# A change to a kernel

A Trainium2 kernel in Tile. Each change is traced through the code before it is run; then its result is given, and at the end why.

## The inputs

From the reference program:

~~~python
kernel_name = 'mk_sandwich_d1_jaxref_r8_e9f66d'
~~~

The reference program's inputs, by name, type and shape:

~~~text
L0_attn_x: float32 [1, 2048, 256]
L0_attn_wq_codes: float32 [256, 2048]
L0_attn_wq_scales: float32 [8, 2048]
L0_attn_bq: float32 [2048]
L0_attn_wk_codes: float32 [256, 2048]
L0_attn_wk_scales: float32 [8, 2048]
L0_attn_bk: float32 [2048]
L0_attn_wv_codes: float32 [256, 2048]
L0_attn_wv_scales: float32 [8, 2048]
L0_attn_bv: float32 [2048]
L0_attn_wo_codes: float32 [2048, 256]
L0_attn_wo_scales: float32 [64, 256]
L0_attn_bo: float32 [256]
L0_ffn_Wr: float32 [256, 8]
L0_ffn_Wg: float32 [8, 256, 176]
L0_ffn_Wu: float32 [8, 256, 176]
L0_ffn_Wd: float32 [8, 176, 256]
~~~

## The kernel

This version passes the check below.

~~~python
from contextlib import ExitStack
import concourse.bass as bass
import concourse.tile as tile
from concourse import bass_isa, mybir
from concourse.masks import make_identity
from concourse._compat import with_exitstack
F32 = mybir.dt.float32
F32R = mybir.dt.float32r
BF = mybir.dt.bfloat16
HP = mybir.dt.float16
I32 = mybir.dt.int32
U32 = mybir.dt.uint32
AF = mybir.ActivationFunctionType
ALU = mybir.AluOpType
AX = mybir.AxisListType
PSUM = bass.MemoryType.PSUM
DRAM = bass.MemoryType.DRAM
S = 2048
D = 256
NH = 16
F = NH * 128
NT = S // 128
E = 8
I = 176
EI = E * I
NCH = EI // 128
EPS = 1e-5
ISQ = 1.0 / 128.0 ** 0.5
XS = 1024.0
PS = 16384.0
@with_exitstack
def sandwich(
    ctx: ExitStack,
    tc: tile.TileContext,
    x: bass.AP,
    wq_codes: bass.AP,
    wq_scales: bass.AP,
    bq: bass.AP,
    wk_codes: bass.AP,
    wk_scales: bass.AP,
    bk: bass.AP,
    wv_codes: bass.AP,
    wv_scales: bass.AP,
    bv: bass.AP,
    wo_codes: bass.AP,
    wo_scales: bass.AP,
    bo: bass.AP,
    wr: bass.AP,
    wg: bass.AP,
    wu: bass.AP,
    wd: bass.AP,
    sel: bass.AP,
    out: bass.AP,
):
    nc = tc.nc
    const = ctx.enter_context(tc.tile_pool(name="const", bufs=1))
    dram = ctx.enter_context(tc.tile_pool(name="dram", bufs=1, space=DRAM))
    ot_d = [dram.tile([128, NH, 2, 512], HP, name=f"ot_d{b}") for b in range(4)]
    nhalf = const.tile([128, 4], F32)
    nc.gpsimd.memset(nhalf, -0.5)
    bqT = const.tile([128, NH], F32)
    bkT = const.tile([128, NH], F32)
    sig = const.tile([128, 4], F32)
    def rstd_of(mv, n, pool):
        v = pool.tile([128, n], F32, name="ln_v")
        nc.vector.tensor_scalar(v, mv[:, :, 1], EPS, None, ALU.add)
        r = pool.tile([128, n], F32, name="ln_r")
        nc.gpsimd.tensor_tensor(r, v, nhalf[:, :n], ALU.pow)
        return r
    small = ctx.enter_context(tc.tile_pool(name="small", bufs=4))
    attn_ctx = ExitStack()
    xpool = attn_ctx.enter_context(tc.tile_pool(name="xT", bufs=1))
    xnT = xpool.tile([128, NT, 4, 128], HP)
    wpool = attn_ctx.enter_context(tc.tile_pool(name="w", bufs=2))
    stage = attn_ctx.enter_context(tc.tile_pool(name="stage", bufs=1))
    def load_w(g, which, stage):
        codes, scales = {
            "q": (wq_codes, wq_scales),
            "k": (wk_codes, wk_scales),
            "v": (wv_codes, wv_scales),
        }[which]
        cols = bass.ts(g, 512)
        sc = stage.tile([128, 2, 512], F32, name="st_s")
        sv = scales.rearrange("(kc b) n -> b kc n", b=4)
        for b in range(4):
            nc.gpsimd.dma_start(
                out=sc[32 * b : 32 * b + 32],
                in_=sv[b : b + 1, :, cols].to_broadcast([32, 2, 512]),
            )
        cd = stage.tile([128, 2, 512], F32, name="st_c")
        nc.gpsimd.dma_start(
            out=cd, in_=codes.rearrange("(kc p) n -> p kc n", p=128)[:, :, cols]
        )
        if which == "v":
            nc.gpsimd.tensor_scalar(sc, sc, sig[:, 1:2], 1.0, ALU.mult, ALU.mult)
        else:
            nc.gpsimd.tensor_scalar(sc, sc, 1.0 / XS, 1.0, ALU.mult, ALU.mult)
        w = wpool.tile([128, 2, 512], BF, name="w" + which)
        nc.gpsimd.tensor_tensor(w, cd, sc, ALU.mult)
        return w
    W = {}
    def get_w(g, pool):
        if g < NH // 4 and g not in W:
            W[g] = {w: load_w(g, w, pool) for w in ("k", "q", "v")}
    psS = attn_ctx.enter_context(tc.tile_pool(name="psS", bufs=3, space=PSUM))
    psA = attn_ctx.enter_context(tc.tile_pool(name="psA", bufs=1, space=PSUM))
    kqv = attn_ctx.enter_context(tc.tile_pool(name="kqv", bufs=2))
    soft = attn_ctx.enter_context(tc.tile_pool(name="soft", bufs=2))
    with tc.tile_pool(name="start", bufs=2) as st:
        smax = st.tile([128, 128], F32, bufs=1)
        nc.scalar.dma_start(
            out=smax, in_=wv_scales.rearrange("b (c n) -> (b c) n", n=128)
        )
        xv = x.rearrange("b (c t p) d -> p (b c) t d", p=128, t=4)
        xts = []
        for c in range(4):
            xt = st.tile([128, 4, D], F32, name="xt")
            nc.sync.dma_start(out=xt, in_=xv[:, c])
            xts.append(xt)
            if c == 0:
                nc.scalar.dma_start(out=bqT, in_=bq.rearrange("(h p) -> p h", p=128))
                nc.scalar.dma_start(out=bkT, in_=bk.rearrange("(h p) -> p h", p=128))
                sm = st.tile([128, 4], F32, bufs=1)
                nc.vector.tensor_reduce(sm[:, 0:1], smax, AX.X, ALU.max)
                nc.vector.tensor_scalar(sm[:, 1:2], sm[:, 0:1], 1e-30, None, ALU.max)
                nc.gpsimd.partition_all_reduce(
                    sm[:, 2:3], sm[:, 1:2], 128, bass_isa.ReduceOp.max
                )
                nc.vector.tensor_scalar(
                    sm.bitcast(I32)[:, 3:4],
                    sm.bitcast(I32)[:, 2:3],
                    0x7F800000,
                    None,
                    ALU.bitwise_and,
                )
                nc.vector.tensor_scalar(
                    sig[:, 2:3], sm[:, 3:4], 0.125, None, ALU.mult
                )
                nc.vector.reciprocal(sig[:, 0:1], sig[:, 2:3])
                nc.vector.tensor_scalar(
                    sig[:, 1:2], sig[:, 0:1], 1.0 / XS, None, ALU.mult
                )
            mv = st.tile([128, 4, 2], F32, name="mv")
            for t in range(4):
                bs = st.tile([128, 6], F32, name="bs", bufs=4)
                nc.vector.bn_stats(bs, xt[:, t, :])
                nc.vector.bn_aggr(mv[:, t, :], bs)
            r = rstd_of(mv, 4, st)
            r2 = st.tile([128, 4], F32, name="r2")
            nc.vector.tensor_scalar(r2, r, XS, None, ALU.mult)
            xn = st.tile([128, 4, D], F32, name="xn")
            for t in range(4):
                nc.vector.tensor_scalar(
                    xn[:, t, :], xt[:, t, :], mv[:, t, 0:1], r2[:, t : t + 1],
                    ALU.subtract, ALU.mult,
                )
            xhl = st.tile([128, 4, 2, D], HP, name="xhl")
            nc.scalar.copy(xhl[:, :, 0, :], xn)
            nc.vector.tensor_tensor(xhl[:, :, 1, :], xn, xhl[:, :, 0, :], ALU.subtract)
            nc.sync.dma_start_transpose(
                out=xnT[:, 4 * c : 4 * c + 4].rearrange("p t j q -> p (t j) q"),
                in_=xhl.rearrange("p t l d -> p (t l d)"),
            )
        get_w(0, st)
    pt = attn_ctx.enter_context(tc.tile_pool(name="pt", bufs=2))
    K = {}
    Q = {}
    V = {}
    def proj_qk(which, h, b):
        w = W[h // 4][which]
        bias = (bqT if which == "q" else bkT)[:, h : h + 1]
        ps = psA.tile([128, 512], F32, name="pj")
        col = bass.ts(h % 4, 128)
        n = 0
        for kc in range(2):
            for hl in range(2):
                nc.tensor.matmul(
                    ps, w[:, kc, col], xnT[:, 4 * b : 4 * b + 4, hl * 2 + kc, :],
                    start=(n == 0), stop=(n == 3),
                )
                n += 1
        t = kqv.tile([128, 2, 512], F32R, name=which + "T", bufs=8 if which == "k" else 2)
        nc.scalar.activation(t[:, 0, :], ps, AF.Identity, bias=bias)
        nc.vector.scalar_tensor_tensor(
            t[:, 1, :], ps, bias, t[:, 0, :].bitcast(F32), ALU.add, ALU.subtract
        )
        (Q if which == "q" else K)[(h, b)] = t
    def proj_v(p, t0, n):
        w = W[p // 2]["v"]
        col = bass.ts(p % 2, 256)
        ps = psA.tile([128, 512], F32, name="pj")
        for j in range(n):
            i = 0
            for kc in range(2):
                for hl in range(2):
                    nc.tensor.matmul(
                        ps[:, bass.ts(j, 256)], xnT[:, t0 + j, hl * 2 + kc, :],
                        w[:, kc, col], start=(i == 0), stop=(i == 3),
                    )
                    i += 1
        if t0 % 4 == 0:
            V[(p, t0 // 4)] = kqv.tile([128, 2, 4, 256], HP, name="v", bufs=7)
        v = V[(p, t0 // 4)]
        sl = slice(t0 % 4, t0 % 4 + n)
        psv = ps[:, : n * 256].rearrange("p (t d) -> p t d", d=256)
        nc.scalar.copy(v[:, 0, sl, :], psv)
        nc.vector.tensor_tensor(v[:, 1, sl, :], psv, v[:, 0, sl, :], ALU.subtract)
    PT = {}
    def scores_half(h, t, half, m):
        q = Q[(h, t // 4)]
        qc = bass.ts(t % 4, 128)
        s = psS.tile([128, 2, 512], F32, name="s")
        for j in range(2):
            k = K[(h, 2 * half + j)]
            nc.tensor.matmul(s[:, j, :], q[:, 0, qc], k[:, 0, :], start=True, stop=False)
            nc.tensor.matmul(s[:, j, :], q[:, 0, qc], k[:, 1, :], start=False, stop=False)
        for j in range(2):
            k = K[(h, 2 * half + j)]
            nc.tensor.matmul(s[:, j, :], q[:, 1, qc], k[:, 0, :], start=False, stop=True)
        nc.vector.tensor_reduce(
            m[:, half : half + 1], s.rearrange("p a b -> p (a b)"), AX.X, ALU.max
        )
        return s
    def negmax(m):
        nc.vector.tensor_scalar(
            m[:, 2:3], m[:, 0:1], m[:, 1:2], -ISQ, ALU.max, ALU.mult
        )
    def softmax(h, t, ss, m):
        p = soft.tile([128, S], F32, name="p")
        for half in range(2):
            nc.scalar.activation(
                p[:, bass.ts(half, 1024)], ss[half].rearrange("p a b -> p (a b)"),
                AF.Exp, bias=m[:, 2:3], scale=ISQ, accum_out=m[:, 3 + half : 4 + half],
            )
        return p
    def high_part(h, t, m, p):
        nc.vector.tensor_scalar(
            m[:, 5:6], m[:, 3:4], m[:, 4:5], 1.0 / PS, ALU.add, ALU.mult
        )
        nc.vector.reciprocal(m[:, 6:7], m[:, 5:6])
        hl = soft.tile([128, 2, S], HP, name="hl")
        nc.scalar.activation(hl[:, 0, :], p, AF.Copy, scale=m[:, 6:7])
        if t % 4 == 0:
            PT[(h, t // 4)] = pt.tile([128, 4, 32, 128], HP, name="pt")
        nc.sync.dma_start_transpose(
            out=PT[(h, t // 4)][:, t % 4, 0:16, :], in_=hl[:, 0, :]
        )
        return hl
    def low_part(h, t, m, p, hl, half):
        c = bass.ts(half, 1024)
        nc.vector.scalar_tensor_tensor(
            hl[:, 1, c], p[:, c], m[:, 6:7], hl[:, 0, c], ALU.mult, ALU.subtract
        )
        if half == 1:
            nc.sync.dma_start_transpose(
                out=PT[(h, t // 4)][:, t % 4, 16:32, :], in_=hl[:, 1, :]
            )
    pvps = {}
    def pv_part(h, b, c0, c1):
        d = PT[(h, b)]
        if c0 == 0:
            pvps[(h, b)] = psA.tile([128, 512], F32, name="pv")
        ps = pvps[(h, b)]
        dc = bass.ts(h % 2, 128)
        for c in range(c0, c1):
            v = V[(h // 2, c // 4)]
            vh, vl = v[:, 0, c % 4, dc], v[:, 1, c % 4, dc]
            nc.tensor.matmul(ps, vh, d[:, :, c, :], start=(c == 0), stop=False)
            nc.tensor.matmul(ps, vh, d[:, :, 16 + c, :], start=False, stop=False)
            nc.tensor.matmul(ps, vl, d[:, :, c, :], start=False, stop=(c == 15))
        if c1 == 16:
            o = soft.tile([128, 2, 512], HP, name="o")
            nc.scalar.activation(o[:, 0, :], ps, AF.Copy, scale=1.0 / PS)
            nc.vector.scalar_tensor_tensor(
                o[:, 1, :], ps, 1.0 / PS, o[:, 0, :], ALU.mult, ALU.subtract
            )
            nc.gpsimd.dma_start(out=ot_d[b][:, h], in_=o)
    proj_qk("q", 0, 0)
    for b in range(4):
        proj_qk("k", 0, b)
    for u in range(2):
        proj_v(0, 2 * u, 2)
    FILL = {0: ("q", 0, 1), 2: ("k", 1, 0), 4: ("q", 0, 2), 6: ("k", 1, 1),
            8: ("q", 0, 3), 10: ("k", 1, 2), 12: ("q", 1, 0), 14: ("k", 1, 3)}
    LAG = 6
    NS = NH * NT
    prev = None
    for g in range(NS + LAG + 4):
        h, t = divmod(g, NT)
        pvb, pvq = divmod(g - LAG, 4)
        pvh, pvb = divmod(pvb, 4)
        do_pv = 0 <= g - LAG < NS
        ss = []
        if g < NS:
            m = small.tile([128, 8], F32, name="m")
            for half in range(2):
                ss.append(scores_half(h, t, half, m))
        if do_pv:
            pv_part(pvh, pvb, 4 * pvq, 4 * pvq + 4)
        if g < NS:
            negmax(m)
        if prev is not None:
            low_part(*prev, 0)
        if g < NS:
            p = softmax(h, t, ss, m)
            if t in FILL:
                kind, dh, b = FILL[t]
                if h + dh < NH:
                    proj_qk(kind, h + dh, b)
            if h == 0 and t < 6:
                proj_v(0, 4 + 2 * t, 2)
            elif h % 2 == 0 and t in (3, 5, 7, 8) and h > 0:
                proj_v(h // 2, 12 + (3, 5, 7, 8).index(t), 1)
            elif h % 2 == 0 and t in (9, 11, 13, 15) and h + 2 < NH:
                proj_v(h // 2 + 1, (t - 9) // 2, 1)
            elif h % 2 == 1 and t % 2 == 1 and h + 1 < NH:
                proj_v((h + 1) // 2, 4 + t // 2, 1)
        cur = None
        if g < NS:
            cur = (h, t, m, p, high_part(h, t, m, p))
        if prev is not None:
            low_part(*prev, 1)
        prev = cur
        if g < NS:
            if t == 8 and h % 4 == 0:
                get_w(h // 4 + 1, stage)
    attn_ctx.close()
    tw = ctx.enter_context(tc.tile_pool(name="tw", bufs=1))
    ident = tw.tile([128, 128], F32)
    make_identity(nc, ident)
    ident_h = tw.tile([128, 128], HP)
    nc.vector.tensor_copy(ident_h, ident)
    iota8 = tw.tile([128, 8], F32)
    nc.gpsimd.iota(iota8, [[1, 8]], base=0, channel_multiplier=0,
                   allow_small_or_imprecise_dtypes=True)
    crow = tw.tile([128, D], F32)
    wo = tw.tile([128, NH, D], BF)
    gw = tw.tile([128, 2, 2, EI], F32R)
    uw = tw.tile([128, 2, 2, EI], F32R)
    dw = tw.tile([128, 2, NCH, D], F32R)
    rw = tw.tile([128, 2, 2, E], F32R)
    selt = tw.tile([16, EI], HP)
    x1 = tw.tile([128, NT, D], F32)
    nc.scalar.dma_start(out=selt, in_=sel)
    p_gu = ctx.enter_context(tc.tile_pool(name="p_gu", bufs=2, space=PSUM))
    p_c = ctx.enter_context(tc.tile_pool(name="p_c", bufs=1, space=PSUM))
    p_d = ctx.enter_context(tc.tile_pool(name="p_d", bufs=1, space=PSUM))
    p_t = ctx.enter_context(tc.tile_pool(name="p_t", bufs=1, space=PSUM))
    with tc.tile_pool(name="tw0", bufs=1) as t0:
        scb = t0.tile([128, NH, D], F32)
        cdo = t0.tile([128, NH, D], F32)
        so = wo_scales.rearrange("(h b) n -> b h n", b=4)
        for b in range(4):
            nc.scalar.dma_start(
                out=scb[32 * b : 32 * b + 32],
                in_=so[b : b + 1].to_broadcast([32, NH, D]),
            )
        nc.sync.dma_start(out=cdo, in_=wo_codes.rearrange("(h p) n -> p h n", p=128))
        for hh in range(4):
            sl = slice(4 * hh, 4 * hh + 4)
            nc.vector.tensor_tensor(wo[:, sl], cdo[:, sl], scb[:, sl], ALU.mult)
        bvT = t0.tile([128, NH], F32)
        nc.scalar.dma_start(out=bvT, in_=bv.rearrange("(h p) -> p h", p=128))
        bob = t0.tile([128, D], F32)
        nc.scalar.dma_start(out=bob, in_=bo.partition_broadcast(128))
        bv3 = t0.tile([128, NH, 3], BF)
        res = t0.tile([128, 2, NH], F32)
        nc.vector.tensor_copy(bv3[:, :, 0], bvT)
        nc.vector.tensor_tensor(res[:, 0], bvT, bv3[:, :, 0], ALU.subtract)
        nc.vector.tensor_copy(bv3[:, :, 1], res[:, 0])
        nc.vector.tensor_tensor(res[:, 1], res[:, 0], bv3[:, :, 1], ALU.subtract)
        nc.vector.tensor_copy(bv3[:, :, 2], res[:, 1])
        pb = p_t.tile([128, 512], F32, name="tp")
        for h in range(NH):
            nc.tensor.matmul(
                pb[:3, :D], bv3[:, h, :], wo[:, h, :], start=(h == 0), stop=(h == NH - 1)
            )
        b3 = t0.tile([3, D], F32)
        nc.vector.tensor_copy(b3, pb[:3, :D])
        one3 = t0.tile([3, 128], F32)
        nc.gpsimd.memset(one3, 1.0)
        pb2 = p_t.tile([128, 512], F32, name="tp")
        nc.tensor.matmul(pb2[:, :D], one3, b3, start=True, stop=True)
        nc.vector.tensor_tensor(crow, pb2[:, :D], bob, ALU.add)
    with tc.tile_pool(name="tw1", bufs=1) as t1:
        for src, dst in ((wg, gw), (wu, uw)):
            stg = t1.tile([128, 2, EI], F32, name="stg")
            for kc in range(2):
                nc.scalar.dma_start(
                    out=stg[:, kc].rearrange("p (e i) -> p e i", e=E),
                    in_=src.rearrange("e (kc p) i -> kc p e i", p=128)[kc],
                )
                nc.scalar.copy(dst[:, 0, kc], stg[:, kc])
                nc.vector.tensor_tensor(
                    dst[:, 1, kc], stg[:, kc], dst[:, 0, kc].bitcast(F32), ALU.subtract
                )
        stg = t1.tile([128, NCH, D], F32, name="stg")
        nc.scalar.dma_start(
            out=stg, in_=wd.rearrange("e i d -> (e i) d").rearrange("(c p) d -> p c d", p=128)
        )
        nc.scalar.copy(dw[:, 0], stg)
        nc.vector.tensor_tensor(dw[:, 1], stg, dw[:, 0].bitcast(F32), ALU.subtract)
        rst = t1.tile([128, 2, E], F32)
        nc.scalar.dma_start(out=rst, in_=wr.rearrange("(kc p) e -> p kc e", p=128))
        nc.vector.tensor_copy(rw[:, 0], rst)
        nc.vector.tensor_tensor(rw[:, 1], rst, rw[:, 0].bitcast(F32), ALU.subtract)
    tp = ctx.enter_context(tc.tile_pool(name="tp", bufs=2))
    hpool = ctx.enter_context(tc.tile_pool(name="hp", bufs=3))
    XT = {}
    CT = {}
    def out_proj(b):
        oin = []
        for j in range(4):
            oi = tp.tile([128, 4, 2, 512], HP, name="oi", bufs=4)
            nc.sync.dma_start(out=oi, in_=ot_d[b][:, 4 * j : 4 * j + 4])
            oin.append(oi)
        xt = tp.tile([128, 4, D], F32, name="xt")
        nc.sync.dma_start(
            out=xt, in_=x.rearrange("b (c t p) d -> p (b c) t d", p=128, t=4)[:, b]
        )
        at = tp.tile([128, 4, D], F32, name="at", bufs=1)
        mv = tp.tile([128, 4, 2], F32, name="mv")
        for t in range(4):
            ps = p_t.tile([128, 512], F32, name="tp")
            n = 0
            for h in range(NH):
                for hl in range(2):
                    nc.tensor.matmul(
                        ps[:, :D], oin[h // 4][:, h % 4, hl, bass.ts(t, 128)], wo[:, h, :],
                        start=(n == 0), stop=(n == 2 * NH - 1),
                    )
                    n += 1
            nc.vector.scalar_tensor_tensor(
                at[:, t, :], ps[:, :D], sig[:, 2:3], crow, ALU.mult, ALU.add
            )
            bs = tp.tile([128, 6], F32, name="bs", bufs=4)
            nc.vector.bn_stats(bs, at[:, t, :])
            nc.vector.bn_aggr(mv[:, t, :], bs)
        r = rstd_of(mv, 4, tp)
        mv2 = tp.tile([128, 4, 2], F32, name="mv2")
        for t in range(4):
            x1t = x1[:, 4 * b + t, :]
            nc.vector.tensor_scalar(
                at[:, t, :], at[:, t, :], mv[:, t, 0:1], r[:, t : t + 1],
                ALU.subtract, ALU.mult,
            )
            nc.vector.tensor_tensor(x1t, at[:, t, :], xt[:, t, :], ALU.add)
            bs = tp.tile([128, 6], F32, name="bs", bufs=4)
            nc.vector.bn_stats(bs, x1t)
            nc.vector.bn_aggr(mv2[:, t, :], bs)
        r2 = rstd_of(mv2, 4, tp)
        xn = tp.tile([128, 4, D], F32, name="xn2", bufs=1)
        xT = tp.tile([128, 2, 2, 512], F32R, name="xT")
        for t in range(4):
            nc.vector.tensor_scalar(
                xn[:, t, :], x1[:, 4 * b + t, :], mv2[:, t, 0:1], r2[:, t : t + 1],
                ALU.subtract, ALU.mult,
            )
        for kc in range(2):
            ps = p_t.tile([128, 512], F32, name="tp")
            for t in range(4):
                nc.tensor.transpose(ps[:, bass.ts(t, 128)], xn[:, t, bass.ts(kc, 128)], ident)
            nc.scalar.copy(xT[:, 0, kc], ps)
            nc.vector.tensor_tensor(
                xT[:, 1, kc], ps, xT[:, 0, kc].bitcast(F32), ALU.subtract
            )
        XT[b] = xT
        ps = p_t.tile([128, 512], F32, name="tp")
        for t in range(4):
            n = 0
            tc_ = bass.ts(t, 128)
            for kc in range(2):
                for a, w in ((0, 0), (0, 1), (1, 0)):
                    nc.tensor.matmul(
                        ps[:, 8 * t : 8 * t + 8], xT[:, a, kc, tc_], rw[:, w, kc, :],
                        start=(n == 0), stop=(n == 5),
                    )
                    n += 1
        lg = tp.tile([128, 4, 8], F32, name="lg")
        nc.vector.tensor_copy(lg, ps[:, :32].rearrange("p (t e) -> p t e", e=8))
        mx = tp.tile([128, 4, 8], F32, name="mx")
        ix = tp.tile([128, 4, 8], U32, name="ix")
        for t in range(4):
            nc.vector.max(mx[:, t, :], lg[:, t, :])
            nc.vector.max_index(ix[:, t, :], mx[:, t, :], lg[:, t, :])
        ixf = tp.tile([128, 4, 2], F32, name="ixf")
        nc.vector.tensor_copy(ixf, ix[:, :, 0:2])
        w12 = tp.tile([128, 4, 2], F32, name="w12")
        d12 = tp.tile([128, 4, 2], F32, name="d12")
        nc.vector.tensor_tensor(d12[:, :, 0], mx[:, :, 0], mx[:, :, 1], ALU.subtract)
        nc.vector.tensor_tensor(d12[:, :, 1], mx[:, :, 1], mx[:, :, 0], ALU.subtract)
        nc.scalar.activation(w12, d12, AF.Sigmoid)
        cw = tp.tile([128, 4, 2, 8], F32, name="cw")
        chl = tp.tile([128, 4, 16], HP, name="chl")
        for t in range(4):
            for j in range(2):
                nc.vector.tensor_scalar(
                    cw[:, t, j, :], iota8, ixf[:, t, j : j + 1], w12[:, t, j : j + 1],
                    ALU.is_equal, ALU.mult,
                )
        c32 = tp.tile([128, 4, 8], F32, name="c32")
        nc.vector.tensor_tensor(c32, cw[:, :, 0, :], cw[:, :, 1, :], ALU.add)
        nc.vector.tensor_scalar(c32, c32, 4096.0, None, ALU.mult)
        nc.vector.tensor_copy(chl[:, :, 0:8], c32)
        nc.vector.tensor_tensor(chl[:, :, 8:16], c32, chl[:, :, 0:8], ALU.subtract)
        pc = p_t.tile([16, 512], HP, name="tp")
        for t in range(4):
            nc.tensor.transpose(pc[:, bass.ts(t, 128)], chl[:, t, :], ident_h)
        cT = tp.tile([16, 512], HP, name="cT")
        nc.vector.tensor_copy(cT, pc)
        CT[b] = cT
    def ffn(b, mid):
        xT, cT = XT[b], CT[b]
        dps = p_d.tile([128, 4, D], F32, name="dps")
        hs = {}
        def down(c):
            hh = hs.pop(c)
            for t in range(4):
                tc_ = bass.ts(t, 128)
                nc.tensor.matmul(dps[:, t, :], hh[:, 0, tc_], dw[:, 0, c], start=(c == 0 and t % 2 == 0), stop=False)
                nc.tensor.matmul(dps[:, t, :], hh[:, 0, tc_], dw[:, 1, c], start=False, stop=False)
                nc.tensor.matmul(dps[:, t, :], hh[:, 1, tc_], dw[:, 0, c], start=False, stop=(c == NCH - 1 and t % 2 == 1))
        for c in range(NCH):
            cs = bass.ts(c, 128)
            pss = []
            for nm, w in (("g", gw), ("u", uw)):
                ps = p_gu.tile([128, 512], F32, name=nm)
                n = 0
                for kc in range(2):
                    for a, wl in ((0, 0), (1, 0), (0, 1)):
                        nc.tensor.matmul(
                            ps, w[:, wl, kc, cs], xT[:, a, kc, :],
                            start=(n == 0), stop=(n == 5),
                        )
                        n += 1
                pss.append(ps)
            pc = p_c.tile([128, 512], F32, name="c")
            nc.tensor.matmul(pc, selt[:, cs], cT, start=True, stop=True)
            sg = hpool.tile([128, 512], F32, name="sg")
            nc.scalar.activation(sg, pss[0], AF.Sigmoid)
            cu = hpool.tile([128, 512], F32, name="cu")
            nc.scalar.copy(cu, pc)
            nc.vector.tensor_tensor(sg, sg, pss[0], ALU.mult)
            nc.vector.tensor_tensor(cu, cu, pss[1], ALU.mult)
            nc.vector.tensor_tensor(sg, sg, cu, ALU.mult)
            hh = hpool.tile([128, 2, 512], F32R, name="hh")
            nc.scalar.copy(hh[:, 0], sg)
            nc.vector.tensor_tensor(hh[:, 1], sg, hh[:, 0].bitcast(F32), ALU.subtract)
            hs[c] = hh
            if c == 4 and mid is not None:
                mid()
            if c >= 2:
                down(c - 2)
        down(NCH - 2)
        down(NCH - 1)
        y = tp.tile([128, 4, D], F32, name="y")
        nc.scalar.copy(y, dps)
        mv = tp.tile([128, 4, 2], F32, name="mv")
        for t in range(4):
            bs = tp.tile([128, 6], F32, name="bs", bufs=4)
            nc.vector.bn_stats(bs, y[:, t, :])
            nc.vector.bn_aggr(mv[:, t, :], bs)
        r = rstd_of(mv, 4, tp)
        for t in range(4):
            nc.vector.tensor_scalar(
                y[:, t, :], y[:, t, :], mv[:, t, 0:1], r[:, t : t + 1],
                ALU.subtract, ALU.mult,
            )
        nc.vector.tensor_tensor(y, y, x1[:, 4 * b : 4 * b + 4, :], ALU.add)
        nc.sync.dma_start(
            out=out.rearrange("b (c t p) d -> p (b c) t d", p=128, t=4)[:, b], in_=y
        )
    out_proj(0)
    out_proj(1)
    for b in range(4):
        ffn(b, (lambda b=b: out_proj(b + 2)) if b < 2 else None)
_INS = [
    "L0_attn_x", "L0_attn_wq_codes", "L0_attn_wq_scales", "L0_attn_bq",
    "L0_attn_wk_codes", "L0_attn_wk_scales", "L0_attn_bk",
    "L0_attn_wv_codes", "L0_attn_wv_scales", "L0_attn_bv",
    "L0_attn_wo_codes", "L0_attn_wo_scales", "L0_attn_bo",
    "L0_ffn_Wr", "L0_ffn_Wg", "L0_ffn_Wu", "L0_ffn_Wd",
]
def kernel(**inputs):
    import numpy as np
    import concourse.bacc as bacc
    from concourse.bass_utils import run_bass_kernel_spmd
    nc = bacc.Bacc("TRN2", target_bir_lowering=False, num_devices=1)
    arrays, args = {}, []
    def add(name, a):
        a = np.ascontiguousarray(a)
        arrays[name] = a
        args.append(
            nc.dram_tensor(name, a.shape, mybir.dt.from_np(a.dtype), kind="ExternalInput").ap()
        )
    for name in _INS:
        add(f"in_{name}", inputs[name])
    sel = np.zeros((16, EI), np.float16)
    for e in range(E):
        sel[e, e * I : (e + 1) * I] = 2.0 ** -12
        sel[8 + e, e * I : (e + 1) * I] = 2.0 ** -12
    add("const_sel", sel)
    args.append(nc.dram_tensor("out_0", (1, S, D), F32, kind="ExternalOutput").ap())
    with tile.TileContext(nc) as tc:
        sandwich(tc, *args)
    r = run_bass_kernel_spmd(nc, [arrays], core_ids=[0])
    return r.results[0]["out_0"]
~~~

## The check

Each version is built for the chip and then run in the instruction-level simulator with its race detector on. The run must end, and the outputs must be finite and agree with the reference within bounds. A version can fail by a data race, a semaphore race, a deadlock, NaN or inf, wrong values, a read of memory that it has not written, or a refusal by the build. The simulator fills memory that was never written with NaN and refuses most reads of bytes that still belong to an earlier tile. Tile gives a tile its slot at its first write; tiles of one tag take their slots in the order in which the code first writes them, while other ready work may be reordered; a deadlock over slots is found when the kernel is built.

## Change 1, to the kernel above

~~~diff
--- before.py
+++ after.py
@@ -602,6 +602,7 @@
     add("const_sel", sel)
     args.append(nc.dram_tensor("out_0", (1, S, D), F32, kind="ExternalOutput").ap())
     with tile.TileContext(nc) as tc:
-        sandwich(tc, *args)
+        with tc.manual_schedule():
+            sandwich(tc, *args)
     r = run_bass_kernel_spmd(nc, [arrays], core_ids=[0])
     return r.results[0]["out_0"]
~~~

### Trace

1. The diff has one hunk. In `kernel`, `sandwich(tc, *args)` moves inside `with tc.manual_schedule():`. No tile, shape, tag, bank, index or operand changes. What changes is the mode in which every instruction of `sandwich` is ordered. The name indicates that the written order is kept instead of the scheduler's own. The body of the mode is not printed.

2. What ordering did before: ready work could pass other work, and a first write without a free slot could stand aside until the slot's old tile was released. Question: does the written order alone release every slot before its next first write? For each tag, this asks whether the last access of the tile `bufs` places earlier is written before the new tile's first write.

3. Attention PSUM. `s` has `bufs=3` with two tiles per `g`. Both are last read in `softmax` of the same `g`, before `scores_half` of `g+1`. `pj` is evacuated within each projection. `pv` ends at `c1 == 16`, before the next `c0 == 0`. These tags close in written order.

4. `kT` has `bufs=8`: four tiles at the start and four for head 1 at t=2, 6, 10, 14. The ninth, (2,0), is written at h=1, t=2, and its slot's tile (0,0) was last read at h=0, t=15. `qT` has `bufs=2`: (0,2) is written at t=4, after (0,0)'s last read at t=3. (1,0) is written at t=12, after (0,2)'s last read at t=11. Both close.

5. `v` has `bufs=7`. The eighth tile, V(1,3), is first written at h=2, t=3, which is g=35. V(0,0) is last read by head 1, block 3, quarter 0, at g-6=28, so g=34. This closes by one step.

6. `pt` has `bufs=2`. PT(0,0) is written at g=0, PT(0,1) at g=4, PT(0,2) at g=8 in `high_part`. PT(0,0) is read by `pv_part` at g=6 to 9, one quarter per step; quarter 3 is at g=9. So PT(0,2)'s first write stands ahead of PT(0,0)'s last read. If slots are handed out strictly in written order, there is none to give at g=8. If only each engine's own order is kept, the transpose on sync may wait for the PE reads at g=9: those reads and `scores_half(9)` need only earlier results. Under that weaker reading this place is not yet a cycle.

7. The tail. `xT` in `tp` takes the default `bufs=2`. The code runs `out_proj(0)`, `out_proj(1)`, then `ffn(0, mid)` with `mid` = `out_proj(2)`, called at `if c == 4 and mid is not None`. NCH is 1408/128 = 11, so chunks c=5 to 10 follow the call. Each reads `xT[:, a, kc, :]` of XT[0] on PE.

8. `out_proj(2)` opens the third `xT`, whose slot belongs to XT[0] or XT[1]. XT[0] has reads left in c=5 to 10, and XT[1] is not read until `ffn(1)`. Its first write, `nc.scalar.copy(xT[:, 0, kc], ps)`, therefore needs a release that comes after the later chunks. After it in written order come the router matmuls reading `xT[:, a, kc, tc_]`, on PE and ahead of the c=5 gate matmuls.

9. With PE in written order the ring is complete. The c=5 matmuls stand behind the router matmuls. The router matmuls need the copy into XT[2]. The copy needs the slot of XT[0], and that needs the c=5 to 10 matmuls. The Trainium skill states that MATMULs start and complete in program order, with only LDWEIGHTS pulled ahead, so the hardware cannot break the ring. `cT`, also with two slots, repeats it: `pc` for c=5 to 10 reads CT[0] after CT[2]'s write.

10. Other causes: operands and sizes are those of the original, so no operand rule or space total is touched. No numeric expression moves. That leaves the ordering, plus the unlikely case that the mode only hints and still lets work pass.

11. Forecast: the written order has first writes ahead of the releases they need, at `pt` in g=8 and, as a cycle through PE itself, at `xT` within `ffn(0)`. With order held, slot allocation cannot advance; the build should report a deadlock, `pt` first if allocation is globally in order. The remaining doubt is the unprinted body of the mode.

Verdict before the run: it deadlocks (chance of passing: 7 in 100).

### Result

The version deadlocked.

~~~text
DeadlockException: Deadlock detected!
Tile tp_14193 (needed by I-14194, InstMatmult from kernel.py::462) is waiting for a slot of tag 'tp' (without tag= or offset=, a tile's tag is its name) of pool 'p_t' (bufs=1); all of that tag's slots are held by tp_14186.
Tile xT_14181 (needed by I-14191, InstTensorCopy from kernel.py::463) is waiting for a slot of tag 'xT' (without tag= or offset=, a tile's tag is its name) of pool 'tp' (bufs=2); all of that tag's slots are held by xT_13476, xT_13751.
If the tiles on a line above must be live at the same time, raise bufs= for their tag or give some of them another tag.
  line 604, in kernel: with tile.TileContext(nc) as tc:
~~~

## Trying a fix

Steps 7 to 9 found this: xT_14181 is XT[2], its holders xT_13476 and xT_13751 are XT[0] and XT[1]. The uncopied tp_14186 keeps tp_14193 out. Calling `mid` at the last chunk puts XT[0]'s and CT[0]'s reads first, without more SBUF.

~~~diff
--- before.py
+++ after.py
@@ -548,5 +548,5 @@
             nc.vector.tensor_tensor(hh[:, 1], sg, hh[:, 0].bitcast(F32), ALU.subtract)
             hs[c] = hh
-            if c == 4 and mid is not None:
+            if c == NCH - 1 and mid is not None:
                 mid()
             if c >= 2:
~~~

At c=10 the gate, up and `pc` matmuls are written before `mid()`, so the old `xT` and `cT` tiles can be released; `ffn(1)` repeats this for block 3. The `hh` tiles live across the call are three, as `bufs=3` allows, and space totals stay. The message names no attention tile, so that part seems to have been scheduled. What remains is a race or slot fault that the deadlock hid. Chance of passing: 88 in 100.

The patched version passed the check.

The run confirms that writing the last chunk's reads ahead of `mid()` removes the deadlock, and no hidden fault appeared; the patched version was not run on a chip. The patch cures the fault and keeps `manual_schedule`. It gives up having `out_proj(2)` and `out_proj(3)` written in chunk 4 of the FFN, ahead of chunks 5 to 10. More slots for `xT` and `cT` would be another place to mend.

## Why change 1 failed

The deciding rule: in kept order, a tile's first write may not wait for a slot whose last read is written later on an engine that this wait holds up. The message and the code show it. In the passing kernel ready work could be reordered, so the later chunks could pass the blocked transposes; the mode, whose body is not printed, took that freedom away.

On a chip. The build stops while the instructions are being ordered, so no program exists and nothing reaches a chip.

The trace in hindsight. Steps 7 to 9 decided it, by the real cause. Step 8 is false in "XT[1] is not read until `ffn(1)`": the router matmuls in `out_proj(1)` already read it, though it does stay live into `ffn(1)`. Step 9's ring runs through the router matmuls; the message shows PE held earlier, at the transpose that needs `tp_14193`.

Step 11's conditional "`pt` first" is settled: `pt` is not in the message, and the patched version leaves its `bufs=2` alone, so step 6's place is no fault there. The doubt about a mode that only hints is settled for this build. Steps 1, 10 and 11 rested on its unprinted body. The `cT` repeat in step 9 is not in the message; the patched version moves those reads ahead together with those of `xT`, so no run shows it alone.

To carry over. When a kernel is put under `tc.manual_schedule()`, check each tag for a first write that stands ahead of the last read of the tile holding its slot, as a callback in the middle of a loop, such as `mid()` in `ffn`, can bring about. If the wait for that slot also holds up the engine that makes the read, directly or through other waits, one cure is a slot in the tag for each tile live at once, another is to write the first write after that read. If it does not, as at `pt`, the written order can stand.
